# A change to a kernel

A Trainium2 kernel in raw Bass for eight cores. Each change is traced through the code before it is run; then its result is given, and at the end why.

## The inputs

The reference program's inputs, by name, type and shape, before any split over the cores:

~~~text
L0_attn_hidden_states: float32 [8, 2048, 1024]
L0_attn_Wq: float32 [256, 1024]
L0_attn_Wk: float32 [256, 1024]
L0_attn_Wv: float32 [1024, 1024]
L0_attn_Wo: float32 [1024, 1024]
L0_attn_g_weight: float32 [64]
L0_ffn_W1: float32 [4096, 1024]
L0_ffn_b1: float32 [4096]
L0_ffn_W2: float32 [1024, 4096]
L0_ffn_b2: float32 [1024]
~~~

## The kernel

This version passes the check below. Parts that the changes do not touch are left out, as marked.

~~~python
import contextlib
import math
import numpy as np
import concourse.bass as bass
import concourse.mybir as mybir
from concourse.bass_utils import run_bass_kernel_spmd
F32 = mybir.dt.float32
BF16 = mybir.dt.bfloat16
AF = mybir.ActivationFunctionType
ALU = mybir.AluOpType
AX = mybir.AxisListType.X
T = 2048
D = 1024
E = 64
FF = 4096
NT = 16
KD = 8
NI = 32
NJ = 32
SC = 1.0 / math.sqrt(32.0)
BI = 4.0 / math.sqrt(32.0)
KB = 1024
SBUF_BASE = 16512
EMPTIED_BY = {"q": "D", "k": "D", "v": "A", "kx": "A", "qfa": "A", "qfb": "A",
              "qf1": "AD", "th": "D", "wo0": "D", "wo1": "D"}
TH_SLOT = 28
N_SETUP = 29
def unit_table():
    order = [("q", 0), ("k", 0), ("v", 0), ("kx", 0), ("qfa", 0), ("qfb", 0),
             ("qf1", 0)]
    for i in range(NI):
        if i + 1 < NI:
            order += [("v", i + 1), ("kx", i + 1), ("qfa", i + 1),
                      ("qfb", i + 1), ("qf1", i + 1)]
        if i % 4 == 2 and i // 4 < 7:
            order += [("q", i // 4 + 1), ("k", i // 4 + 1)]
        if i == TH_SLOT:
            order += [("th", 0)]
        if i >= 18:
            order += [("wo0", i - 2), ("wo1", i - 2)]
    order += [("wo0", 30), ("wo1", 30), ("wo0", 31), ("wo1", 31)]
    return order
UNITS = unit_table()
UID = {u: n for n, u in enumerate(UNITS)}
A_DONE = []
D_DONE = []
# ... lines 47 to 49 left out
LOADS = [("a1", n) for n in range(16)] + [("t1", n) for n in range(3)]
# ... lines 51 to 54 left out
LOADS += [("t2", n) for n in range(3, 16)]
LID = {x: n for n, x in enumerate(LOADS)}
STG = [n % 2 for n in range(len(LOADS))]
STG[LID[("t2", 14)]] = 1
STG[LID[("t2", 15)]] = 1
ORD = [STG[:n + 1].count(STG[n]) for n in range(len(LOADS))]
A1_SLOTS = [6, 8, 10, 12, 14] + list(range(16, 27))
def updates(i):
    return i + 1 if i < 15 else i
def pair_of(g):
    if g < 4:
        return ("SS", "ST")[g % 2]
    return ("Y", "W", "SS", "ST")[g % 4]
def build_program():
    nc = bass.Bass("TRN2", target_bir_lowering=False)
    x_d = nc.dram_tensor("x", [T, D], F32, kind="ExternalInput").ap()
    wqk_d = nc.dram_tensor("wqk", [2, 128, KD, 256], F32, kind="ExternalInput").ap()
    wv_d = nc.dram_tensor("wv", [2, 128, KD, 512], F32, kind="ExternalInput").ap()
    wo_d = nc.dram_tensor("wo", [128, KD, D], F32, kind="ExternalInput").ap()
    g_d = nc.dram_tensor("g128", [128, 1], F32, kind="ExternalInput").ap()
    w1_d = nc.dram_tensor("w1r", [16, 128, 2048], F32, kind="ExternalInput").ap()
    b1_d = nc.dram_tensor("b1r", [128, 32], F32, kind="ExternalInput").ap()
    w2_d = nc.dram_tensor("w2r", [16, 128, 2048], F32, kind="ExternalInput").ap()
    b2_d = nc.dram_tensor("b2r", [1, D], F32, kind="ExternalInput").ap()
    out_d = nc.dram_tensor("out", [T, D], F32, kind="ExternalOutput").ap()
    res_scr = nc.dram_tensor("res_scr", [T, D], F32, kind="Internal").ap()
    def at(name, shape, dt, off_kb):
        return nc.alloc_sbuf_tensor_at(name, shape, dt,
                                       offset=SBUF_BASE + int(off_kb * KB))
    xnT = at("xnT", [128, NT, KD, 128], BF16, 0)
# ... lines 85 to 95 left out
    res = at("res", [128, 2, 512], F32, 32)
    osb = at("osb", [128, 2, 512], F32, 36)
    xre = at("xre", [128, 2, D], F32, 60)
    rst = at("rst", [128, 2, D], F32, 68)
    wqk = at("wqk_sb", [128, 2, KD, 256], BF16, 76)
    wv = at("wv_sb", [128, 2, KD, 512], BF16, 84)
    xr = at("xr", [128, 3, D], F32, 100)
    xn_tm = at("xn_tm", [128, 2, D], BF16, 112)
    wo = at("wo_sb", [128, KD, D], BF16, 100)
    yT = at("yT", [128, NT, KD, 128], BF16, 116)
    qblk = at("qblk", [128, 2, 8, 512], BF16, 148)
    qT = at("qT", [128, 2, 512], BF16, 164)
    kT = at("kT", [128, 2, 512], BF16, 166)
    v = at("v", [128, 2, 512], BF16, 168)
    kx = at("kx", [128, 2, 8, 64], BF16, 170)
    kf0 = at("kf0", [128, 2, 8, 8, 16], BF16, 172)
    kf1 = at("kf1", [128, 2, 2, 128], BF16, 176)
    qf0 = at("qf0", [128, 2, 8, 128], BF16, 177)
    qf1 = at("qf1", [128, 2, 2, 128], BF16, 181)
    Am = at("Am", [128, 2, 8, 128], BF16, 182)
    st0 = at("st0", [128, 2, 512], BF16, 186)
# ... lines 117 to 119 left out
    L0 = at("L0", [128, 8, 8, 16], BF16, 194)
    L1 = at("L1", [128, 2, 128], BF16, 196)
    KX = at("KX", [128, 8, 64], BF16, 196.5)
    tril = at("tril", [128, 128], BF16, 197.5)
    tril05 = at("tril05", [128, 128], BF16, 197.75)
    tio = at("tio", [128, 8, 16], F32, 198)
    Ix = at("Ix", [128, 8, 25], BF16, 198.5)
    Bh = at("Bh", [128, 8], F32, 199)
    mio = at("mio", [128, 2, 4], F32, 199.25)
    mtmp = at("mtmp", [128, 4], F32, 199.5)
    m1 = at("m1", [128, 4], F32, 199.75)
    C_G, C_EPS, C_BI, C_Z, C_O = 0, 1, 2, 3, 4
    C_S1, C_S2, C_TH, C_T1, C_T1N, C_T2, C_T2N = 5, 6, 7, 8, 9, 10, 11
    C_A1, C_A2 = 16, 32
    C_B1 = 48
    C_ST = 80
    C_MV = 104
    C_SD = 108
    C_RC = 110
    C_SS = 112
    C_SR = 128
    C_RI = 144
    C_ONES = 256
    def cc(col, n=1):
        return consts[:, col:col + n]
    nc.const_aps.register(F32, 0.0, cc(C_Z))
    nc.const_aps.register(F32, 1.0, cc(C_O))
    pSS = nc.alloc_psum_tensor("pSS", [128, 1024], F32)
    pST = nc.alloc_psum_tensor("pST", [128, 1024], F32)
    pY = nc.alloc_psum_tensor("pY", [128, 1024], F32)
    pW = nc.alloc_psum_tensor("pW", [128, 1024], F32)
    PAIR = {"SS": pSS, "ST": pST, "Y": pY, "W": pW}
    def out_bank(n):
        t = (pY, pY, pW, pW, pSS, pSS, pST, pST)[n % 8]
        return t[:, 512 * (n % 2):512 * (n % 2) + 512]
    def work_bank(u):
        return pW[:, 512 * (u % 2):512 * (u % 2) + 512]
    ctx = contextlib.ExitStack()
    def S(name):
        return ctx.enter_context(nc.semaphore(name))
    class Ring:
        def __init__(self, name, k):
            self.s = [S(f"{name}{n}") for n in range(k)]
        def inc(self, dma, i):
            dma.then_inc(self.s[i % len(self.s)], 16)
        def wait_done(self, e, i):
            e.wait_ge(self.s[i % len(self.s)], 16 * (i // len(self.s) + 1))
    dC = S("dC"); dB2 = S("dB2"); dX = Ring("dX", 3); dXT = Ring("dXT", 2)
    dQK = [S("dQK0"), S("dQK1")]; dV = [S("dV0"), S("dV1")]; dWO = S("dWO")
    dQB = S("dQB"); dYT = Ring("dYT", 2); dXR = Ring("dXR", 2)
    dRS = Ring("dRS", 2); dRL = Ring("dRL", 2); dO = Ring("dO", 2)
    dL = [S("dL0"), S("dL1")]
    sIO = S("sIO"); sSU = S("sSU")
    sLB = S("sLB"); sLA = S("sLA"); sLS = S("sLS"); sLR = S("sLR"); sXN = S("sXN")
    pS = S("pS"); pWU = S("pWU"); pYD = S("pYD"); pU = S("pU"); pH = S("pH")
    pTH = S("pTH"); pO = S("pO")
    aSQ = S("aSQ"); aW = S("aW"); aYS = S("aYS"); aRS = S("aRS"); aS0 = S("aS0")
    sA1 = S("sA1"); sA2 = S("sA2"); aG = S("aG")
    dMK = S("dMK"); dW = S("dW"); dKF = S("dKF"); dRD = S("dRD"); dRC = S("dRC")
    dNM = S("dNM"); dS1 = S("dS1"); sTR = S("sTR"); sTH = S("sTH"); sTC = S("sTC")
    sWOG = S("sWOG"); sT1 = S("sT1"); sT2 = S("sT2"); sTA = S("sTA")
    dRB = S("dRB"); dOE = S("dOE")
    def load_done(e, key):
        n = LID[key]
        e.wait_ge(dL[STG[n]], 16 * ORD[n])
    def unit_filled(e, key):
        e.wait_ge(pWU, UID[key] + 1)
    def unit_emptied(e, u):
        kind = UNITS[u][0]
        if "A" in EMPTIED_BY[kind]:
            e.wait_ge(aW, A_DONE[u])
        if "D" in EMPTIED_BY[kind]:
            e.wait_ge(dW, D_DONE[u])
    def ln_tiles(i):
        if i == 0:
            return (5, 6)
        if i <= 9:
            return (i + 6,)
        return ()
    def sync_stream(e):
        e.dma_start(out=cc(C_G), in_=g_d).then_inc(dC, 16)
        e.dma_start(out=consts[:, C_B1:C_B1 + 32], in_=b1_d).then_inc(dC, 16)
        for t in range(3):
            dX.inc(e.dma_start(out=xr[:, t, :], in_=x_d[t * 128:(t + 1) * 128, :]), t)
        def xn_out(t):
            e.wait_ge(sXN, t + 1)
            if t >= 2:
                dXT.wait_done(e, t - 2)
            dXT.inc(e.dma_start(
                out=xnT[:, t, :, :],
                in_=xn_tm[:, t % 2, :].rearrange("p (b i) -> p b i", b=KD, i=128),
                transpose=True), t)
            if t + 3 < NT:
                dX.inc(e.dma_start(out=xr[:, t % 3, :],
                                   in_=x_d[(t + 3) * 128:(t + 4) * 128, :]), t + 3)
        def q_blocks(B):
            e.wait_ge(dW, D_DONE[UID[("q", B)]])
            for h in range(8):
                e.dma_start(out=qblk[16 * h:16 * h + 16, B % 2, h, :],
                            in_=qT[16 * h:16 * h + 16, B % 2, :]).then_inc(dQB, 16)
        def y_out(i):
            e.wait_ge(dNM, i + 1)
            if i >= 2:
                dYT.wait_done(e, i - 2)
            dYT.inc(e.dma_start(
                out=yT[:, i % 16, 4 * (i // 16):4 * (i // 16) + 4, :],
                in_=ytm[:, i % 2, :].rearrange("p (b i) -> p b i", b=4, i=128),
                transpose=True), i)
        def x_again(c):
            if c >= 2:
                e.wait_ge(dW, D_DONE[UID[("wo1", 16 + c - 2)]])
            dXR.inc(e.dma_start(out=xre[:, c % 2, :],
                                in_=x_d[c * 128:(c + 1) * 128, :]), c)
        def res_out(c):
            e.wait_ge(dW, D_DONE[UID[("wo1", 16 + c)]])
            dRS.inc(e.dma_start(out=res_scr[c * 128:(c + 1) * 128, :],
                                in_=rst[:, c % 2, :]), c)
        for t in range(4):
            xn_out(t)
        q_blocks(0)
        xn_out(4)
        for i in range(NI):
            if i >= 1:
                y_out(i - 1)
            for t in ln_tiles(i):
                xn_out(t)
            if i % 4 == 2 and i // 4 < 7:
                q_blocks(i // 4 + 1)
            if i == 16:
                x_again(0)
# ... lines 250 to 256 left out
        def res_in(n):
            t, dh = (n % 16), n // 16
            if n >= 2:
                e.wait_ge(dOE, n - 1)
            dRL.inc(e.dma_start(out=res[:, n % 2, :],
                                in_=res_scr[t * 128:(t + 1) * 128,
                                            dh * 512:(dh + 1) * 512]), n)
        def final_out(n):
            t, dh = (n % 16), n // 16
            e.wait_ge(dOE, n + 1)
            dO.inc(e.dma_start(out=out_d[t * 128:(t + 1) * 128,
                                         dh * 512:(dh + 1) * 512],
                               in_=osb[:, n % 2, :]), n)
# ... lines 270 to 280 left out
    def gp_stream(e):
        e.dma_start(out=wqk[:, 0, :, :], in_=wqk_d[0]).then_inc(dQK[0], 16)
        e.iota(tio[:].rearrange("p a b -> p (a b)"), [[1, 128]], base=0,
               channel_multiplier=-1,
               allow_small_or_imprecise_dtypes=True).then_inc(sIO, 1)
        e.iota(mio[:, 0, :], [[-8, 4]], base=0, channel_multiplier=1,
               allow_small_or_imprecise_dtypes=True).then_inc(sIO, 1)
        e.iota(mio[:, 1, :], [[-16, 4]], base=-64, channel_multiplier=1,
               allow_small_or_imprecise_dtypes=True).then_inc(sIO, 1)
        e.dma_start(out=wv[:, 0, :, :], in_=wv_d[0]).then_inc(dV[0], 16)
        e.dma_start(out=wqk[:, 1, :, :], in_=wqk_d[1]).then_inc(dQK[1], 16)
        e.dma_start(out=wv[:, 1, :, :], in_=wv_d[1]).then_inc(dV[1], 16)
        e.dma_start(out=b2bc[:], in_=b2_d.broadcast_to([128, D])).then_inc(dB2, 16)
        for n, (kind, u) in enumerate(LOADS):
            if kind == "a1" and u == 6:
                e.wait_ge(sXN, NT)
                dXT.wait_done(e, NT - 2)
                dXT.wait_done(e, NT - 1)
                e.dma_start(out=wo[:], in_=wo_d).then_inc(dWO, 16)
            before = [m for m in range(n) if STG[m] == STG[n]]
            if before:
                was, wu = LOADS[before[-1]]
                done = {"a1": sA1, "a2": sA2, "t1": sT1, "t2": sT2}[was]
                e.wait_ge(done, wu + 1)
            src = w1_d[u] if kind in ("a1", "t1") else w2_d[u]
            e.dma_start(out=stg[:, STG[n], :], in_=src).then_inc(dL[STG[n]], 16)
    def vec_stream(e):
        su = [0]
        def pub(ins):
            su[0] += 1
            ins.then_inc(sSU, 1)
        def fence():
            e.wait_ge(sSU, su[0])
        pub(e.memset(cc(C_EPS), 1e-5))
        pub(e.memset(cc(C_BI), BI))
        pub(e.memset(cc(C_Z), 0.0))
        pub(e.memset(cc(C_O), 1.0))
        pub(e.memset(consts[:, C_ONES:C_ONES + 128], 1.0))
        pub(e.memset(qblk[:].rearrange("p a h t -> p (a h t)").bitcast(F32), 0.0))
        pub(e.memset(L1[:], 0.0))
        pub(e.memset(kf1[:], 0.0))
        pub(e.memset(qf1[32:64], 0.0))
        pub(e.memset(m1[:], 0.0))
        fence()
        pub(e.memset(kf1[:, :, :, 32:33], 1.0))
        pub(e.memset(qf1[32:33], 1.0))
        pub(e.memset(m1[32:33], 1.0))
        e.wait_ge(sIO, 3)
        t2 = tio[:].rearrange("p a b -> p (a b)")
        pub(e.tensor_single_scalar(tril[:], t2, 0.0, ALU.is_ge))
        pub(e.tensor_scalar(tril05[:], t2, 0.0, 0.5, ALU.is_ge, ALU.mult))
        pub(e.tensor_single_scalar(Ix[:, :, 0:16], tio[:], 0.0, ALU.is_equal))
        pub(e.tensor_single_scalar(Ix[:, :, 16:25], tio[:, :, 0:9], 0.0,
                                   ALU.is_equal))
        pub(e.tensor_scalar(mtmp[0:32], mio[0:32, 0, :], 0.0, 1.0 / 32, ALU.is_ge,
                            ALU.mult))
        pub(e.tensor_scalar(mtmp[64:128], mio[64:128, 1, :], 0.0, 0.25, ALU.is_ge,
                            ALU.mult))
        fence()
        pub(e.scalar_tensor_tensor(m1[0:32], mio[0:32, 0, :], 7.0, mtmp[0:32],
                                   ALU.is_le, ALU.mult))
        pub(e.scalar_tensor_tensor(m1[64:128], mio[64:128, 1, :], 15.0, mtmp[64:128],
                                   ALU.is_le, ALU.mult))
# ... lines 344 to 358 left out
        pub(e.tensor_copy(
            bass.AP(L1[:].tensor, L1[:].offset + 64,
                    [list(L1[:].ap[0]), [128, 2], [16, 4], [1, 16]]),
            bass.AP(Ix[:].tensor, Ix[:].offset,
                    [list(Ix[:].ap[0]), [100, 2], [25, 4], [1, 16]])))
        pub(e.tensor_copy(KX[:, :, 0:24], Ix[:, :, 0:24]))
        pub(e.tensor_copy(KX[:, :, 24:48], Ix[:, :, 1:25]))
        fence()
        pub(e.scalar_tensor_tensor(KX[:, :, 48:64], Ix[:, :, 0:16], 2.0,
                                   Bh[:].unsqueeze(2).broadcast_to([128, 8, 16]),
                                   ALU.mult, ALU.subtract))
        assert su[0] == N_SETUP
        def ln_a(t):
            dX.wait_done(e, t)
            s6 = C_ST + 12 * (t % 2)
            e.bn_stats(cc(s6, 6), xr[:, t % 3, 0:512]).then_inc(sLB, 1)
            e.bn_stats(cc(s6 + 6, 6), xr[:, t % 3, 512:1024]).then_inc(sLB, 1)
            e.wait_ge(sLB, 2 * t + 2)
            e.bn_aggr(cc(C_MV + 2 * (t % 2), 2), cc(s6, 12)).then_inc(sLA, 1)
        def ln_b(t):
            e.wait_ge(sLS, t + 1)
            e.reciprocal(cc(C_RC + t % 2), cc(C_SD + t % 2)).then_inc(sLR, 1)
            if t >= 2:
                dXT.wait_done(e, t - 2)
            e.wait_ge(sLR, t + 1)
            e.tensor_scalar(xn_tm[:, t % 2, :], xr[:, t % 3, :],
                            cc(C_MV + 2 * (t % 2)), cc(C_RC + t % 2),
                            ALU.subtract, ALU.mult).then_inc(sXN, 1)
        def empty_qk(kind, B):
            u = UID[(kind, B)]
            unit_filled(e, (kind, B))
            dst = qT if kind == "q" else kT
            e.tensor_copy(dst[:, B % 2, :], work_bank(u)).then_inc(dW, 1)
        def features_k(i):
            b = i % 2
            e.wait_ge(aW, A_DONE[UID[("kx", i)]])
            k16 = kx[:, b, :, 0:16]
            p0 = list(k16.ap[0])
            e.tensor_tensor(kf0[:, b, :, 0, :], k16, kx[:, b, :, 48:64], ALU.mult)
            e.tensor_tensor(
                kf0[:, b, :, 2:8:2, :],
# ... lines 400 to 414 left out
            e.tensor_copy(
                bass.AP(o1.tensor, o1.offset + 64, [q1, [128, 2], [16, 4], [1, 16]]),
                bass.AP(k16.tensor, k16.offset, [p0, [256, 2], [64, 4], [1, 16]])
            ).then_inc(dKF, 1)
        def raw_q(i):
            u = UID[("qf1", i)]
            unit_filled(e, ("qf1", i))
            e.tensor_copy(qf1[64:128, i % 2, :, :],
                          work_bank(u)[64:128, 0:256].rearrange(
                              "p (g f) -> p g f", g=2, f=128)).then_inc(dW, 1)
        def rms_and_scale(i):
            b = i % 2
            e.wait_ge(aRS, i + 1)
            ri = cc(C_RI + 8 * b, 8)
            e.reciprocal(ri, cc(C_SR + 8 * b, 8)).then_inc(dRC, 1)
            if i >= 2:
                dYT.wait_done(e, i - 2)
            e.wait_ge(dRC, i + 1)
            e.tensor_tensor(
                ytm[:, b, :].rearrange("p (h f) -> p h f", h=8, f=E),
                pY[:, 512 * b:512 * b + 512].rearrange("p (h f) -> p h f", h=8, f=E),
                ri.unsqueeze(2).broadcast_to([128, 8, E]), ALU.mult).then_inc(dNM, 1)
        def empty_wo(i):
            c = i - 16
            for dh in range(2):
                key = (f"wo{dh}", i)
                unit_filled(e, key)
                if dh == 0:
                    dXR.wait_done(e, c)
                    if c >= 2:
                        dRS.wait_done(e, c - 2)
                sl = slice(dh * 512, dh * 512 + 512)
                e.tensor_tensor(rst[:, c % 2, sl], work_bank(UID[key]),
                                xre[:, c % 2, sl], ALU.add).then_inc(dW, 1)
        def threshold(src, n, col):
            e.tensor_scalar(cc(C_TH), src, 1.0 / (FF * D), 1e-8, ALU.mult,
                            ALU.max).then_inc(sTH, 1)
            e.wait_ge(sTH, n + 1)
            e.tensor_scalar(cc(col), cc(C_TH), 0.5, None, ALU.mult).then_inc(sTC, 1)
            e.tensor_scalar(cc(col + 1), cc(C_TH), -0.5, None,
                            ALU.mult).then_inc(sTC, 1)
            e.wait_ge(sTC, 2 * n + 2)
        tern = [0]
        def ternary(dst, key, col, done):
            load_done(e, key)
            src = stg[:, STG[LID[key]], :]
            e.tensor_single_scalar(dst, src, cc(col + 1), ALU.is_lt).then_inc(sTA, 1)
            tern[0] += 1
            e.wait_ge(sTA, tern[0])
            e.scalar_tensor_tensor(dst, src, cc(col), dst, ALU.is_gt,
                                   ALU.subtract).then_inc(done, 1)
        def ternary1(u):
            if u >= 3:
                e.wait_ge(pH, 4 * (u - 2))
            s = (2 * u) % 6
            ternary(w1t[:, s:s + 2, :, :].rearrange("p s k f -> p (s k f)"),
                    ("t1", u), C_T1, sT1)
        def ternary2(u):
            if u == 0:
                for c in (14, 15):
                    dRS.wait_done(e, c)
            if u >= 4:
                e.wait_ge(pH, {4: 56, 5: 60}.get(u, 64))
            if u == 15:
                e.wait_ge(pO, 16)
            ternary(w2t[u][:].rearrange("p j f -> p (j f)"), ("t2", u), C_T2, sT2)
        ln_a(0)
        ln_a(1)
        ln_b(0)
        ln_b(1)
        ln_a(2)
        ln_a(3)
        ln_b(2)
        ln_b(3)
        empty_qk("q", 0)
        empty_qk("k", 0)
        ln_a(4)
        ln_b(4)
        features_k(0)
        raw_q(0)
        for i in range(NI):
            B = i // 4
            b = i % 2
            e.wait_ge(aSQ, i + 1)
            e.tensor_tensor(Am[:, b, :, :], Am[:, b, :, :],
                            tril[:].unsqueeze(1).broadcast_to([128, 8, 128]),
                            ALU.mult).then_inc(dMK, 1)
            for t in ln_tiles(i):
                ln_a(t)
# ... lines 504 to 509 left out
            if i + 1 < NI:
                raw_q(i + 1)
            e.wait_ge(aYS, i + 1)
            e.tensor_reduce(cc(C_SS + 8 * b, 8),
                            ysq[:, b, :].rearrange("p (h f) -> p h f", h=8, f=E),
                            AX, ALU.add).then_inc(dRD, 1)
            if i % 16 < 15:
                e.wait_ge(pU, updates(i))
                e.tensor_tensor(
                    st1[:, (i + 1) % 2, :, :].rearrange("p g (j f) -> p g j f",
                                                        j=4, f=E),
                    pST[:, 512:1024].rearrange("p (g j f) -> p g j f", g=2, j=4, f=E),
                    m1[:].unsqueeze(1).unsqueeze(3).broadcast_to([128, 2, 4, E]),
                    ALU.mult).then_inc(dS1, 1)
            if i % 4 == 2 and B < 7:
                empty_qk("q", B + 1)
                empty_qk("k", B + 1)
            if i == 14:
                e.wait_ge(dWO, 16)
                e.wait_ge(dC, 32)
                for k in range(KD):
                    e.tensor_scalar(wo[:, k, :], wo[:, k, :], cc(C_G), None,
                                    ALU.mult).then_inc(sWOG, 1)
            if i == TH_SLOT - 1:
                e.wait_ge(sA1, 16)
                e.tensor_reduce(cc(C_S1), cc(C_A1, 16), AX, ALU.add).then_inc(sTR, 1)
            if i == TH_SLOT:
                unit_filled(e, ("th", 0))
                th = work_bank(UID[("th", 0)])[:, 0:1]
                e.tensor_copy(cc(C_S1), th).then_inc(dW, 1)
                e.wait_ge(dW, D_DONE[UID[("th", 0)]])
                threshold(cc(C_S1), 0, C_T1)
            if i >= 18:
# ... lines 543 to 555 left out
        e.tensor_reduce(cc(C_S2), cc(C_A2, 16), AX, ALU.add).then_inc(sTR, 1)
        e.wait_ge(pTH, 1)
        threshold(pY[:, 0:1], 1, C_T2)
        ternary1(12)
# ... lines 560 to 565 left out
        for u in range(3, 15):
            ternary2(u)
        e.wait_ge(dB2, 16)
        for n in range(32):
            dh = n // 16
# ... lines 571 to 573 left out
            e.tensor_tensor(res[:, n % 2, :], res[:, n % 2, :],
                            b2bc[:, dh * 512:dh * 512 + 512], ALU.add).then_inc(dRB, 1)
            e.wait_ge(pO, n + 1)
            if n >= 2:
                dO.wait_done(e, n - 2)
            e.wait_ge(dRB, n + 1)
            e.tensor_tensor(osb[:, n % 2, :], out_bank(n), res[:, n % 2, :],
                            ALU.add).then_inc(dOE, 1)
    def sca_stream(e):
        e.wait_ge(sSU, 4)
        def ln_sqrt(t):
            e.wait_ge(sLA, t + 1)
            e.activation(cc(C_SD + t % 2), cc(C_MV + 2 * (t % 2) + 1), AF.Sqrt,
                         bias=cc(C_EPS)).then_inc(sLS, 1)
        def empty_v(i):
            unit_filled(e, ("v", i))
            e.copy(v[:, i % 2, :], work_bank(UID[("v", i)])).then_inc(aW, 1)
        def empty_kx(i):
            unit_filled(e, ("kx", i))
            e.copy(kx[:, i % 2, :, :].rearrange("p h f -> p (h f)"),
                   work_bank(UID[("kx", i)])).then_inc(aW, 1)
        def features_q(i, half):
            key = (("qfa", "qfb")[half], i)
            unit_filled(e, key)
            e.activation(
                qf0[:, i % 2, 4 * half:4 * half + 4, :].rearrange("p h f -> p (h f)"),
                work_bank(UID[key]), AF.Square).then_inc(aW, 1)
        def features_q1(i):
            unit_filled(e, ("qf1", i))
            e.activation(
                qf1[0:32, i % 2, :, :].rearrange("p g f -> p (g f)"),
                work_bank(UID[("qf1", i)])[0:32, 0:256], AF.Square).then_inc(aW, 1)
        def rms_sqrt(i):
            e.wait_ge(dRD, i + 1)
            e.activation(cc(C_SR + 8 * (i % 2), 8), cc(C_SS + 8 * (i % 2), 8), AF.Sqrt,
                         scale=1.0 / E, bias=cc(C_EPS)).then_inc(aRS, 1)
        def abs_sum(key, col, done):
            load_done(e, key)
            buf = stg[:, STG[LID[key]], :]
            e.activation(buf, buf, AF.Abs, accum_out=cc(col)).then_inc(done, 1)
        for t in range(4):
            ln_sqrt(t)
        empty_v(0)
        ln_sqrt(4)
        empty_kx(0)
        features_q(0, 0)
        features_q(0, 1)
        features_q1(0)
        for i in range(NI):
            b = i % 2
            e.wait_ge(pS, i + 1)
            e.activation(Am[:, b, :, :].rearrange("p h f -> p (h f)"), pSS[:],
                         AF.Square, bias=cc(C_BI), scale=SC).then_inc(aSQ, 1)
            if i >= 1:
                rms_sqrt(i - 1)
# ... lines 629 to 637 left out
            e.activation(ysq[:, b, :], pY[:, 512 * b:512 * b + 512],
                         AF.Square).then_inc(aYS, 1)
            if i % 16 < 15:
                e.wait_ge(pU, updates(i))
                e.mul(st0[:, (i + 1) % 2, :], pST[:, 0:512], 1.0 / 32).then_inc(aS0, 1)
            if i + 1 < NI:
                features_q1(i + 1)
# ... lines 645 to 647 left out
        rms_sqrt(31)
        e.wait_ge(dC, 32)
        for j in range(NJ):
            for p in range(2):
# ... lines 652 to 657 left out
    def ten_stream(e):
        def free_bank(u):
            if u >= 2:
                unit_emptied(e, u - 2)
        def proj_qk(kind, B):
            u = UID[(kind, B)]
            hf, b = B // 4, B % 4
            free_bank(u)
            if kind == "q":
                e.wait_ge(dQK[hf], 16)
                for t in range(4 * b, 4 * b + 4):
                    dXT.wait_done(e, t)
            o = 0 if kind == "q" else 128
            for kd in range(KD):
                mm = e.matmul(work_bank(u), wqk[:, hf, kd, o:o + 128],
                              xnT[:, 4 * b:4 * b + 4, kd, :],
                              start=(kd == 0), stop=(kd == KD - 1))
            mm.then_inc(pWU, 1)
        def proj_v(i):
            u = UID[("v", i)]
            hf, c = i // 16, i % 16
            free_bank(u)
            e.wait_ge(dV[hf], 16)
            dXT.wait_done(e, c)
            for kd in range(KD):
                mm = e.matmul(work_bank(u), xnT[:, c, kd, :], wv[:, hf, kd, :],
                              start=(kd == 0), stop=(kd == KD - 1))
            mm.then_inc(pWU, 1)
        def spread_k(i):
            u = UID[("kx", i)]
            B, c4 = i // 4, i % 4
            free_bank(u)
            e.wait_ge(dW, D_DONE[UID[("k", B)]])
            e.matmul(work_bank(u), kT[:, B % 2, 128 * c4:128 * c4 + 128],
                     KX[:].rearrange("p h f -> p (h f)"),
                     start=True, stop=True).then_inc(pWU, 1)
        def spread_q(i, half):
            key = (("qfa", "qfb")[half], i)
            u = UID[key]
            B, c4 = i // 4, i % 4
            free_bank(u)
            e.wait_ge(dW, D_DONE[UID[("q", B)]])
            for h in range(4):
                mm = e.matmul(work_bank(u)[:, 128 * h:128 * h + 128],
                              L0[:, 4 * half + h, :, :].rearrange("p o i -> p (o i)"),
                              qT[:, B % 2, 128 * c4:128 * c4 + 128],
                              start=True, stop=True)
            mm.then_inc(pWU, 1)
        def spread_q1(i):
            u = UID[("qf1", i)]
            B, c4 = i // 4, i % 4
            free_bank(u)
            for g in range(2):
                mm = e.matmul(work_bank(u)[:, 128 * g:128 * g + 128], L1[:, g, :],
                              qT[:, B % 2, 128 * c4:128 * c4 + 128],
                              start=True, stop=True)
            mm.then_inc(pWU, 1)
        def scores(i):
            B, c4 = i // 4, i % 4
            if c4 == 0:
                e.wait_ge(dQB, 128 * (B + 1))
                e.wait_ge(dW, D_DONE[UID[("k", B)]])
            if i >= 1:
                e.wait_ge(aSQ, i)
            for n in range(2):
                mm = e.matmul(pSS[:, 512 * n:512 * n + 512],
                              kT[:, B % 2, 128 * c4:128 * c4 + 128],
                              qblk[:, B % 2, 4 * n:4 * n + 4,
                                   128 * c4:128 * c4 + 128],
                              start=True, stop=True)
            mm.then_inc(pS, 1)
        def y_before(i):
            b = i % 2
# ... lines 731 to 738 left out
            unit_emptied(e, UID[("qf1", i)])
            e.wait_ge(aS0, updates(i - 1))
            e.wait_ge(dS1, updates(i - 1))
            for g in range(2):
# ... lines 743 to 749 left out
        def y_within(i):
            b = i % 2
            yb = pY[:, 512 * b:512 * b + 512]
            e.wait_ge(dMK, i + 1)
            for h in range(8):
                mm = e.matmul(yb[:, E * h:E * h + E], Am[:, b, h, :],
                              v[:, b, E * h:E * h + E], start=False, stop=True,
                              skip_group_check=True)
            mm.then_inc(pYD, 1)
        def update(i):
            b = i % 2
            first = i % 16 == 0
            e.wait_ge(dKF, i + 1)
            for h in range(8):
                e.matmul(pST[:, E * h:E * h + E],
# ... lines 765 to 767 left out
            for g in range(2):
                mm = e.matmul(pST[:, 512 + 256 * g:768 + 256 * g], kf1[:, b, g, :],
                              v[:, b, 256 * g:256 * g + 256],
                              start=(first and g == 0), stop=True,
                              skip_group_check=True)
            mm.then_inc(pU, 1)
        def proj_out(i, dh):
            u = UID[(f"wo{dh}", i)]
            c = i - 16
            free_bank(u)
            if dh == 0:
                dYT.wait_done(e, i)
                e.wait_ge(sWOG, KD)
            for k in range(KD):
                mm = e.matmul(work_bank(u), yT[:, c, k, :],
                              wo[:, k, 512 * dh:512 * dh + 512],
                              start=(k == 0), stop=(k == KD - 1))
            mm.then_inc(pWU, 1)
        proj_qk("q", 0)
        proj_qk("k", 0)
        proj_v(0)
        e.wait_ge(sSU, N_SETUP)
        spread_k(0)
        spread_q(0, 0)
        spread_q(0, 1)
        spread_q1(0)
        for i in range(NI):
# ... lines 795 to 812 left out
            if i == TH_SLOT:
# ... lines 814 to 816 left out
                e.matmul(work_bank(u)[:, 0:1], consts[:, C_ONES:C_ONES + 128],
                         cc(C_S1), start=True, stop=True).then_inc(pWU, 1)
            if i >= 18:
                proj_out(i - 2, 0)
                proj_out(i - 2, 1)
        def up(j):
            e.wait_ge(sT1, j // 2 + 1)
            for p in range(2):
# ... lines 825 to 833 left out
                if j == 20 and p == 0:
                    e.wait_ge(sTR, 2)
                    e.matmul(pY[:, 0:1], consts[:, C_ONES:C_ONES + 128], cc(C_S2),
                             start=True, stop=True).then_inc(pTH, 1)
                    e.wait_ge(sTH, 2)
                ps = PAIR[pair_of(g)]
                for half in range(2):
                    tb = 2 * p + half
                    for kd in range(KD):
                        mm = e.matmul(ps[:, 512 * half:512 * half + 512],
                                      w1t[:, j % 6, kd, :],
                                      xnT[:, 4 * tb:4 * tb + 4, kd, :],
                                      start=(kd == 0), stop=(kd == KD - 1))
                mm.then_inc(pH, 1)
        up(0)
        proj_out(30, 0)
# ... lines 850 to 855 left out
        def down_free(n):
            if n < 8:
                e.wait_ge(aG, 61 + n // 2)
            else:
                e.wait_ge(dOE, n - 7)
        def down(n, j):
            t, dh = n % 16, n // 16
            return e.matmul(out_bank(n), hT[:, j, 128 * t:128 * t + 128],
                            w2t[8 * dh + j // 4][:, j % 4, :],
                            start=(j == 0), stop=(j == NJ - 1))
        for dh in range(2):
            n0 = 16 * dh
            for j in range(NJ):
                if j % 4 == 0:
                    e.wait_ge(sT2, 8 * dh + j // 4 + 1)
                for n in range(n0, n0 + 8):
# ... lines 872 to 874 left out
                    if j == NJ - 1:
                        mm.then_inc(pO, 1)
            for n in range(n0 + 8, n0 + 16):
                down_free(n)
                for j in range(NJ):
                    mm = down(n, j)
                mm.then_inc(pO, 1)
    with ctx:
        with nc.Block() as block:
# ... lines 884 to 889 left out
def kernel(L0_attn_hidden_states, L0_attn_Wq, L0_attn_Wk, L0_attn_Wv,
           L0_attn_Wo, L0_attn_g_weight, L0_ffn_W1, L0_ffn_b1, L0_ffn_W2,
           L0_ffn_b2):
    def f32(a):
        return np.asarray(a, dtype=np.float32)
    def packed(a):
        return np.ascontiguousarray(a)
# ... lines 897 to 902 left out
    g128 = packed(np.tile(f32(L0_attn_g_weight), 2).reshape(128, 1))
# ... lines 904 to 918 left out
~~~

## The check

Each version is built for the chip and then run in the instruction-level simulator with its race detector on. The run must end, and the outputs must be finite and agree with the reference within bounds. A version can fail by a data race, a semaphore race, a deadlock, NaN or inf, wrong values, a read of memory that it has not written, or a refusal by the build. The simulator fills memory that was never written with NaN and refuses most reads of bytes that still belong to an earlier tile. The race detector takes semaphore waits and drains, with what follows from them, as order. Queue order serves between TensorE's matmuls and transposes, except in the row-tile case below; on another engine it does not order a compute instruction's write after an earlier compute instruction's read, whatever the distance. It also counts as data races, when nothing orders them, two engines on one PSUM bank and 32-partition quadrant, reads included; two matmuls from different row tiles of one tiling mode into one bank and quadrant; and two Pool instructions in which different Q7 cores both read or both write the same 16 partitions, the cores being counted from each operand's start partition. A wait on an engine's compute instruction covers its earlier compute instructions. Most reads of SBUF or PSUM bytes last written under another tensor's name are refused, padding included.

## Change 1, to the kernel above

~~~diff
--- before.py
+++ after.py
@@ -24,7 +24,8 @@
 EMPTIED_BY = {"q": "D", "k": "D", "v": "A", "kx": "A", "qfa": "A", "qfb": "A",
               "qf1": "AD", "th": "D", "wo0": "D", "wo1": "D"}
 TH_SLOT = 28
-N_SETUP = 29
+N_FIRST = 8
+N_SETUP = 27
 def unit_table():
     order = [("q", 0), ("k", 0), ("v", 0), ("kx", 0), ("qfa", 0), ("qfb", 0),
              ("qf1", 0)]
@@ -58,6 +59,7 @@
 STG[LID[("t2", 14)]] = 1
 STG[LID[("t2", 15)]] = 1
 ORD = [STG[:n + 1].count(STG[n]) for n in range(len(LOADS))]
+T_PE = 4
 A1_SLOTS = [6, 8, 10, 12, 14] + list(range(16, 27))
 def updates(i):
     return i + 1 if i < 15 else i
@@ -99,8 +101,12 @@
     rst = at("rst", [128, 2, D], F32, 68)
     wqk = at("wqk_sb", [128, 2, KD, 256], BF16, 76)
     wv = at("wv_sb", [128, 2, KD, 512], BF16, 84)
-    xr = at("xr", [128, 3, D], F32, 100)
-    xn_tm = at("xn_tm", [128, 2, D], BF16, 112)
+    xr = at("xr", [128, 4, D], F32, 60)
+    xn_tm = at("xn_tm", [128, 2, D], BF16, 200)
+    ident = at("ident", [128, 128], BF16, 48)
+    hio = at("hio", [128, 8], F32, 48.25)
+    htmp = at("htmp", [128, 8], F32, 48.5)
+    hmask = at("hmask", [128, 8], F32, 48.75)
     wo = at("wo_sb", [128, KD, D], BF16, 100)
     yT = at("yT", [128, NT, KD, 128], BF16, 116)
     qblk = at("qblk", [128, 2, 8, 512], BF16, 148)
@@ -128,7 +134,7 @@
     mio = at("mio", [128, 2, 4], F32, 199.25)
     mtmp = at("mtmp", [128, 4], F32, 199.5)
     m1 = at("m1", [128, 4], F32, 199.75)
-    C_G, C_EPS, C_BI, C_Z, C_O = 0, 1, 2, 3, 4
+    C_G, C_EPS, C_BI, C_Z, C_O, C_J = 0, 1, 2, 3, 4, 12
     C_S1, C_S2, C_TH, C_T1, C_T1N, C_T2, C_T2N = 5, 6, 7, 8, 9, 10, 11
     C_A1, C_A2 = 16, 32
     C_B1 = 48
@@ -164,18 +170,18 @@
             dma.then_inc(self.s[i % len(self.s)], 16)
         def wait_done(self, e, i):
             e.wait_ge(self.s[i % len(self.s)], 16 * (i // len(self.s) + 1))
-    dC = S("dC"); dB2 = S("dB2"); dX = Ring("dX", 3); dXT = Ring("dXT", 2)
+    dC = S("dC"); dB2 = S("dB2"); dX = Ring("dX", 4); dXT = Ring("dXT", 2)
     dQK = [S("dQK0"), S("dQK1")]; dV = [S("dV0"), S("dV1")]; dWO = S("dWO")
     dQB = S("dQB"); dYT = Ring("dYT", 2); dXR = Ring("dXR", 2)
     dRS = Ring("dRS", 2); dRL = Ring("dRL", 2); dO = Ring("dO", 2)
     dL = [S("dL0"), S("dL1")]
-    sIO = S("sIO"); sSU = S("sSU")
+    sIO = S("sIO"); sMS = S("sMS"); sSU = S("sSU")
     sLB = S("sLB"); sLA = S("sLA"); sLS = S("sLS"); sLR = S("sLR"); sXN = S("sXN")
     pS = S("pS"); pWU = S("pWU"); pYD = S("pYD"); pU = S("pU"); pH = S("pH")
-    pTH = S("pTH"); pO = S("pO")
-    aSQ = S("aSQ"); aW = S("aW"); aYS = S("aYS"); aRS = S("aRS"); aS0 = S("aS0")
+    pTH = S("pTH"); pO = S("pO"); pT = S("pT")
+    aT = S("aT"); aSQ = S("aSQ"); aW = S("aW"); aYS = S("aYS"); aRS = S("aRS"); aS0 = S("aS0")
     sA1 = S("sA1"); sA2 = S("sA2"); aG = S("aG")
-    dMK = S("dMK"); dW = S("dW"); dKF = S("dKF"); dRD = S("dRD"); dRC = S("dRC")
+    dQM = S("dQM"); dMK = S("dMK"); dW = S("dW"); dKF = S("dKF"); dRD = S("dRD"); dRC = S("dRC")
     dNM = S("dNM"); dS1 = S("dS1"); sTR = S("sTR"); sTH = S("sTH"); sTC = S("sTC")
     sWOG = S("sWOG"); sT1 = S("sT1"); sT2 = S("sT2"); sTA = S("sTA")
     dRB = S("dRB"); dOE = S("dOE")
@@ -190,6 +196,12 @@
             e.wait_ge(aW, A_DONE[u])
         if "D" in EMPTIED_BY[kind]:
             e.wait_ge(dW, D_DONE[u])
+    TURN = (pW, pSS, pST, pY)
+    def turned(e, t):
+        if t < T_PE:
+            e.wait_ge(aT, t + 1)
+        else:
+            dXT.wait_done(e, t - T_PE)
     def ln_tiles(i):
         if i == 0:
             return (5, 6)
@@ -197,21 +209,24 @@
             return (i + 6,)
         return ()
     def sync_stream(e):
+        def x_in(t):
+            dX.inc(e.dma_start(out=xr[:, t % 4, :],
+                               in_=x_d[t * 128:(t + 1) * 128, :]), t)
+        def xn_out(t):
+            e.wait_ge(sXN, t + 1)
+            if t >= T_PE:
+                if t >= T_PE + 2:
+                    dXT.wait_done(e, t - T_PE - 2)
+                dXT.inc(e.dma_start(
+                    out=xnT[:, t, :, :],
+                    in_=xn_tm[:, t % 2, :].rearrange("p (b i) -> p b i", b=KD, i=128),
+                    transpose=True), t - T_PE)
+            if t + 4 < NT:
+                x_in(t + 4)
+        for t in range(4):
+            x_in(t)
         e.dma_start(out=cc(C_G), in_=g_d).then_inc(dC, 16)
         e.dma_start(out=consts[:, C_B1:C_B1 + 32], in_=b1_d).then_inc(dC, 16)
-        for t in range(3):
-            dX.inc(e.dma_start(out=xr[:, t, :], in_=x_d[t * 128:(t + 1) * 128, :]), t)
-        def xn_out(t):
-            e.wait_ge(sXN, t + 1)
-            if t >= 2:
-                dXT.wait_done(e, t - 2)
-            dXT.inc(e.dma_start(
-                out=xnT[:, t, :, :],
-                in_=xn_tm[:, t % 2, :].rearrange("p (b i) -> p b i", b=KD, i=128),
-                transpose=True), t)
-            if t + 3 < NT:
-                dX.inc(e.dma_start(out=xr[:, t % 3, :],
-                                   in_=x_d[(t + 3) * 128:(t + 4) * 128, :]), t + 3)
         def q_blocks(B):
             e.wait_ge(dW, D_DONE[UID[("q", B)]])
             for h in range(8):
@@ -234,10 +249,8 @@
             e.wait_ge(dW, D_DONE[UID[("wo1", 16 + c)]])
             dRS.inc(e.dma_start(out=res_scr[c * 128:(c + 1) * 128, :],
                                 in_=rst[:, c % 2, :]), c)
-        for t in range(4):
+        for t in range(5):
             xn_out(t)
-        q_blocks(0)
-        xn_out(4)
         for i in range(NI):
             if i >= 1:
                 y_out(i - 1)
@@ -287,15 +300,25 @@
                allow_small_or_imprecise_dtypes=True).then_inc(sIO, 1)
         e.iota(mio[:, 1, :], [[-16, 4]], base=-64, channel_multiplier=1,
                allow_small_or_imprecise_dtypes=True).then_inc(sIO, 1)
+        e.iota(hio[:], [[-16, 8]], base=0, channel_multiplier=1,
+               allow_small_or_imprecise_dtypes=True).then_inc(sIO, 1)
+        e.memset(L1[:], 0.0).then_inc(sMS, 1)
+        e.memset(kf1[:], 0.0).then_inc(sMS, 1)
+        e.memset(qf1[:], 0.0).then_inc(sMS, 1)
+        e.memset(m1[:], 0.0).then_inc(sMS, 1)
+        e.memset(qblk[:, 1, :, :].rearrange("p h t -> p (h t)").bitcast(F32),
+                 0.0).then_inc(sMS, 1)
+        for t in range(4):
+            dX.wait_done(e, t)
         e.dma_start(out=wv[:, 0, :, :], in_=wv_d[0]).then_inc(dV[0], 16)
+        e.wait_ge(sXN, 8)
         e.dma_start(out=wqk[:, 1, :, :], in_=wqk_d[1]).then_inc(dQK[1], 16)
+        e.wait_ge(sXN, 10)
         e.dma_start(out=wv[:, 1, :, :], in_=wv_d[1]).then_inc(dV[1], 16)
         e.dma_start(out=b2bc[:], in_=b2_d.broadcast_to([128, D])).then_inc(dB2, 16)
         for n, (kind, u) in enumerate(LOADS):
-            if kind == "a1" and u == 6:
+            if kind == "a1" and u == 3:
                 e.wait_ge(sXN, NT)
-                dXT.wait_done(e, NT - 2)
-                dXT.wait_done(e, NT - 1)
                 e.dma_start(out=wo[:], in_=wo_d).then_inc(dWO, 16)
             before = [m for m in range(n) if STG[m] == STG[n]]
             if before:
@@ -311,22 +334,49 @@
             ins.then_inc(sSU, 1)
         def fence():
             e.wait_ge(sSU, su[0])
+        def ln_a(t):
+            dX.wait_done(e, t)
+            s6 = C_ST + 12 * (t % 2)
+            e.bn_stats(cc(s6, 6), xr[:, t % 4, 0:512]).then_inc(sLB, 1)
+            e.bn_stats(cc(s6 + 6, 6), xr[:, t % 4, 512:1024]).then_inc(sLB, 1)
+            e.wait_ge(sLB, 2 * t + 2)
+            e.bn_aggr(cc(C_MV + 2 * (t % 2), 2), cc(s6, 12)).then_inc(sLA, 1)
+        def ln_b(t):
+            e.wait_ge(sLS, t + 1)
+            e.reciprocal(cc(C_RC + t % 2), cc(C_SD + t % 2)).then_inc(sLR, 1)
+            if t >= T_PE + 2:
+                dXT.wait_done(e, t - T_PE - 2)
+            elif t >= 2:
+                e.wait_ge(pT, t - 1)
+            e.wait_ge(sLR, t + 1)
+            e.tensor_scalar(xn_tm[:, t % 2, :], xr[:, t % 4, :],
+                            cc(C_MV + 2 * (t % 2)), cc(C_RC + t % 2),
+                            ALU.subtract, ALU.mult).then_inc(sXN, 1)
         pub(e.memset(cc(C_EPS), 1e-5))
         pub(e.memset(cc(C_BI), BI))
         pub(e.memset(cc(C_Z), 0.0))
         pub(e.memset(cc(C_O), 1.0))
         pub(e.memset(consts[:, C_ONES:C_ONES + 128], 1.0))
-        pub(e.memset(qblk[:].rearrange("p a h t -> p (a h t)").bitcast(F32), 0.0))
-        pub(e.memset(L1[:], 0.0))
-        pub(e.memset(kf1[:], 0.0))
-        pub(e.memset(qf1[32:64], 0.0))
-        pub(e.memset(m1[:], 0.0))
+        e.wait_ge(sIO, 4)
+        pub(e.tensor_single_scalar(ident[:],
+                                   tio[:].rearrange("p a b -> p (a b)"), 0.0,
+                                   ALU.is_equal))
+        pub(e.tensor_single_scalar(htmp[:], hio[:], 0.0, ALU.is_ge))
         fence()
+        pub(e.scalar_tensor_tensor(hmask[:], hio[:], 15.0, htmp[:], ALU.is_le,
+                                   ALU.mult))
+        assert su[0] == N_FIRST
+        ln_a(0)
+        ln_b(0)
+        ln_a(1)
+        ln_b(1)
+        e.wait_ge(sMS, 5)
         pub(e.memset(kf1[:, :, :, 32:33], 1.0))
         pub(e.memset(qf1[32:33], 1.0))
         pub(e.memset(m1[32:33], 1.0))
-        e.wait_ge(sIO, 3)
         t2 = tio[:].rearrange("p a b -> p (a b)")
+        ln_a(2)
+        ln_b(2)
         pub(e.tensor_single_scalar(tril[:], t2, 0.0, ALU.is_ge))
         pub(e.tensor_scalar(tril05[:], t2, 0.0, 0.5, ALU.is_ge, ALU.mult))
         pub(e.tensor_single_scalar(Ix[:, :, 0:16], tio[:], 0.0, ALU.is_equal))
@@ -368,22 +418,8 @@
                                    Bh[:].unsqueeze(2).broadcast_to([128, 8, 16]),
                                    ALU.mult, ALU.subtract))
         assert su[0] == N_SETUP
-        def ln_a(t):
-            dX.wait_done(e, t)
-            s6 = C_ST + 12 * (t % 2)
-            e.bn_stats(cc(s6, 6), xr[:, t % 3, 0:512]).then_inc(sLB, 1)
-            e.bn_stats(cc(s6 + 6, 6), xr[:, t % 3, 512:1024]).then_inc(sLB, 1)
-            e.wait_ge(sLB, 2 * t + 2)
-            e.bn_aggr(cc(C_MV + 2 * (t % 2), 2), cc(s6, 12)).then_inc(sLA, 1)
-        def ln_b(t):
-            e.wait_ge(sLS, t + 1)
-            e.reciprocal(cc(C_RC + t % 2), cc(C_SD + t % 2)).then_inc(sLR, 1)
-            if t >= 2:
-                dXT.wait_done(e, t - 2)
-            e.wait_ge(sLR, t + 1)
-            e.tensor_scalar(xn_tm[:, t % 2, :], xr[:, t % 3, :],
-                            cc(C_MV + 2 * (t % 2)), cc(C_RC + t % 2),
-                            ALU.subtract, ALU.mult).then_inc(sXN, 1)
+        ln_a(3)
+        ln_b(3)
         def empty_qk(kind, B):
             u = UID[(kind, B)]
             unit_filled(e, (kind, B))
@@ -478,15 +514,11 @@
             if u == 15:
                 e.wait_ge(pO, 16)
             ternary(w2t[u][:].rearrange("p j f -> p (j f)"), ("t2", u), C_T2, sT2)
-        ln_a(0)
-        ln_a(1)
-        ln_b(0)
-        ln_b(1)
-        ln_a(2)
-        ln_a(3)
-        ln_b(2)
-        ln_b(3)
         empty_qk("q", 0)
+        e.wait_ge(dW, D_DONE[UID[("q", 0)]])
+        for h in range(8):
+            e.tensor_scalar(qblk[:, 0, h, :], qT[:, 0, :], hmask[:, h:h + 1], None,
+                            ALU.mult).then_inc(dQM, 1)
         empty_qk("k", 0)
         ln_a(4)
         ln_b(4)
@@ -524,10 +556,10 @@
             if i % 4 == 2 and B < 7:
                 empty_qk("q", B + 1)
                 empty_qk("k", B + 1)
-            if i == 14:
+            if i in (16, 17):
                 e.wait_ge(dWO, 16)
                 e.wait_ge(dC, 32)
-                for k in range(KD):
+                for k in range(4 * (i - 16), 4 * (i - 16) + 4):
                     e.tensor_scalar(wo[:, k, :], wo[:, k, :], cc(C_G), None,
                                     ALU.mult).then_inc(sWOG, 1)
             if i == TH_SLOT - 1:
@@ -581,6 +613,7 @@
                             ALU.add).then_inc(dOE, 1)
     def sca_stream(e):
         e.wait_ge(sSU, 4)
+        e.activation(cc(C_J), cc(C_Z), AF.Sqrt)
         def ln_sqrt(t):
             e.wait_ge(sLA, t + 1)
             e.activation(cc(C_SD + t % 2), cc(C_MV + 2 * (t % 2) + 1), AF.Sqrt,
@@ -611,8 +644,15 @@
             load_done(e, key)
             buf = stg[:, STG[LID[key]], :]
             e.activation(buf, buf, AF.Abs, accum_out=cc(col)).then_inc(done, 1)
-        for t in range(4):
+        def turn_out(t):
+            e.wait_ge(pT, t + 1)
+            e.copy(xnT[:, t, :, :].rearrange("p k f -> p (k f)"),
+                   TURN[t][:]).then_inc(aT, 1)
+        ln_sqrt(0)
+        for t in range(1, 4):
             ln_sqrt(t)
+            turn_out(t - 1)
+        turn_out(3)
         empty_v(0)
         ln_sqrt(4)
         empty_kx(0)
@@ -666,7 +706,7 @@
             if kind == "q":
                 e.wait_ge(dQK[hf], 16)
                 for t in range(4 * b, 4 * b + 4):
-                    dXT.wait_done(e, t)
+                    turned(e, t)
             o = 0 if kind == "q" else 128
             for kd in range(KD):
                 mm = e.matmul(work_bank(u), wqk[:, hf, kd, o:o + 128],
@@ -678,7 +718,7 @@
             hf, c = i // 16, i % 16
             free_bank(u)
             e.wait_ge(dV[hf], 16)
-            dXT.wait_done(e, c)
+            turned(e, c)
             for kd in range(KD):
                 mm = e.matmul(work_bank(u), xnT[:, c, kd, :], wv[:, hf, kd, :],
                               start=(kd == 0), stop=(kd == KD - 1))
@@ -715,7 +755,10 @@
         def scores(i):
             B, c4 = i // 4, i % 4
             if c4 == 0:
-                e.wait_ge(dQB, 128 * (B + 1))
+                if B == 0:
+                    e.wait_ge(dQM, 8)
+                else:
+                    e.wait_ge(dQB, 128 * B)
                 e.wait_ge(dW, D_DONE[UID[("k", B)]])
             if i >= 1:
                 e.wait_ge(aSQ, i)
@@ -783,6 +826,15 @@
                               wo[:, k, 512 * dh:512 * dh + 512],
                               start=(k == 0), stop=(k == KD - 1))
             mm.then_inc(pWU, 1)
+        e.wait_ge(sSU, N_FIRST)
+        for t in range(T_PE):
+            e.wait_ge(sXN, t + 1)
+            for kd in range(KD):
+                mm = e.matmul(TURN[t][:, 128 * kd:128 * kd + 128],
+                              xn_tm[:, t % 2, 128 * kd:128 * kd + 128], ident[:],
+                              start=True, stop=True)
+            mm.then_inc(pT, 1)
+        e.wait_ge(aT, 1)
         proj_qk("q", 0)
         proj_qk("k", 0)
         proj_v(0)
~~~

### Trace

1. Hunks, in order.
- Constants: `N_FIRST = 8`, `N_SETUP = 27`, `T_PE = 4`.
- SBUF: `xr` gets 4 slots at 60–76 KB, `xn_tm` moves to 200–204 KB, `ident`/`hio`/`htmp`/`hmask` sit at 48–49 KB, `C_J` is column 12.
- Semaphores: `dX` becomes a ring of 4; `sMS`, `pT`, `aT`, `dQM` are new.
- `TURN`, `turned`: tiles 0–3 wait on `aT`, later tiles on `dXT` index t−4.
- Sync: `x_in`; DMA transposes only for t ≥ 4; `q_blocks(0)` removed.
- Pool: iota `hio`, five memsets, new waits, `wo` load at a1 3 without the `dXT` waits.
- DVE: masks, LN 0–3 inside the setup, masked write of `qblk[:, 0]`, `wo` scaling at i = 16, 17.
- ACT: dummy Sqrt, `turn_out`.
- PE: `turned` in the projections, `scores` waits, four identity-matmul transposes.

2. Counts. Five memsets, `ident`, `htmp` and `hmask` make 8 = `N_FIRST`. The total is 29 − 5 + 3 = 27. `sIO` has four increments for a wait of 4, `sMS` five for 5, `dQM` eight for 8, and `sWOG` 4 + 4 for `KD`. All agree.

3. Space. `xn_tm` starts at 16512 + 204800 = 221312 = 32 × 6916, which is aligned for the DMA transpose. It ends at 225408, which is 3968 bytes below 229376. The allocations of `consts`, `b2bc`, `stg`, `w1t` and `hT` are left out, so their overlap with 48–49 KB and 200–204 KB cannot be checked. No printed tensor lies there, since `m1` ends at 199.77 KB.

4. Does `xr` collide with `xre` (60–68) and `rst` (68–76)? The last read of `xr` is `ln_b(15)`, which raises `sXN` to 16. Sync executes `e.wait_ge(sXN, t + 1)` in `xn_out(15)` at i = 9, before `x_again(0)` at i = 16. `rst` is first written in `empty_wo` behind `dXR.wait_done(e, c)`, whose DMA follows that same wait. Both names are written before they are read.

5. `xr` ring. `x_in(t + 4)` overwrites slot t % 4 after `sXN` ≥ t+1, which also covers the earlier `bn_stats`. t = 0 loads tile 4 (`dX0` to 32) and t = 11 loads tile 15 (`dX3` to 64). Can Pool's `dX.wait_done(e, t)` be met by a later DMA? `x_in(4)` issues only after DVE saw `dX0` at 16, so 16 always comes from `x_in(0)`.

6. New LN order on DVE, write after read.
- `bn_aggr(2)` rewrites `C_MV` slot 0, read by `ln_b(0)` and `ln_sqrt(0)`. `e.wait_ge(sLB, 2 * t + 2)` = 6 covers earlier DVE work, and `sLS` ≥ 1 covered ACT.
- `bn_stats(2)` over the input of `bn_aggr(0)` follows the wait `sLB` ≥ 4 in `ln_a(1)`.
- `reciprocal(2)` follows `sLB` ≥ 6.
- `ln_sqrt(2)` waits `sLA` ≥ 3, which is later than `reciprocal(0)`.

7. `xn_tm` reuse. Tiles 2, 3, 4, 5 wait `pT` ≥ 1, 2, 3, 4, the PE reads of tiles 0–3. Tile 6 waits `dXT` index 0, the transpose of tile 4. Tile 15 waits index 9, tile 13. `xn_out(6)` waits index 0 before issuing index 2 on the same semaphore, so one DMA is in flight per semaphore. `turned(e, 15)` waits index 11, `dXT1` ≥ 96, the sixth increment there.

8. PE transposes. `tio` is column − partition, so `ident` is the identity, and it is read behind `sSU` ≥ 8. The product `xn_tm[tok, feat].T @ ident` is [feat, tok] at columns 128·kd, matching `xnT[:, t, kd, :]`. The fp32 to bf16 copy is exact. Each matmul writes 128 columns inside one bank with `start=True`; the Trainium skill, "PSUM — Partial Sum Buffer", states that this clears the written-bits and not the data, so the four blocks of a bank survive.

9. PSUM bank conflicts. The four tiles use four different tensors, and `turn_out(t)` reads `TURN[t]` behind `pT` ≥ t+1. The first rewrite is `proj_qk("q", 0)` into `pW`, behind `turned` for t = 0..3, that is `aT` ≥ 4. Every later PE write to `pSS`, `pST` or `pY` comes after that wait.

10. Do leftover bits corrupt an accumulation? The upper bank of `pST` begins with `start=(first and g == 0)`, which clears its bits, so g = 1 overwrites. `scores` and the projections start their own groups. The opening matmuls of `pY` and of the lower bank of `pST` are in left-out lines of `y_before` and `update`.

11. `qblk`. `hio` is p − 16h, so `hmask` is 1 exactly on partitions 16h..16h+15. The eight `tensor_scalar` ops write all of slot 0 and give zeros off the block. They read `qT` behind the `dW` wait and `hmask` behind the later `fence()`. Slot 1 is zeroed by Pool; `q_blocks(1)` waits `dW`, raised by DVE after `e.wait_ge(sMS, 5)`. `dQB` reaches 128 at B = 1 and 896 at B = 7, matching `128 * B`. `q_blocks(2)` waits for q 2 to be emptied, which follows both the masked writes and the wait in `scores(4)`.

12. Pool memsets. All operands start at partition 0, so each Q7 core keeps its own 16 partitions. DVE's writes to `L1`, `kf1`, `qf1` and `m1` follow `sMS` ≥ 5. ACT's write to `qf1[0:32]` waits for a PE unit issued after `sSU` ≥ 27.

13. Dummy Sqrt. It reads `C_Z`, the third memset, behind `sSU` ≥ 4. It writes column 12, between `C_T2N` = 11 and `C_A1` = 16, which no printed line reads. The result is 0.

14. `wo`. The removed `dXT` waits guarded the old `xn_tm` at 112–116 KB; no printed tensor now shares 100–116 KB. The scaling waits `dWO` and `dC` ≥ 32, and `proj_out(16, 0)` at i = 18 waits `sWOG` ≥ 8, delivered at i = 17.

15. Progress.
- `ln_b(0)` gives `sXN` 1, then `pT` 1, which frees `ln_b(2)` and `turn_out(0)`.
- ACT alternates sqrt(t) and `turn_out(t − 1)`, each fed by earlier DVE work. `aT` 4 follows `ln_b(3)`.
- `wv[:, 0]` issues before Pool's `sXN` waits.
- `sXN` 8 and 10 arrive at i = 1 and 3. They gate `wqk[:, 1]` (needed at i = 14), `wv[:, 1]` and a1 0 (slot 6).
- a1 3 waits `sXN` 16 from i = 9, and its slot in `A1_SLOTS` is 12.
- `xn_out(4)` blocks Sync until `ln_b(4)`; tile 4 was loaded in `xn_out(0)`, and `scores(0)` no longer needs Sync.

No cycle forms.

16. Weighing. The printed lines show no unordered access, count mismatch or cycle. The riskiest new access is PE rewriting the `TURN` banks that ACT reads, closed by `turned(e, t)` in `proj_qk("q", 0)`. Next comes the reuse of `xn_tm`, closed by `e.wait_ge(pT, t - 1)`. The remaining doubt is the left-out layout around 48 KB and 200 KB. The version is expected to pass.

Verdict before the run: it passes the check (chance of passing: 82 in 100).

### Result

The version passed the check. It also gave the right result on a Trainium2 chip.

## Why change 1 passed

A near version failed with a data race:

~~~text
RaceCondition: Serialization hazard (Pool instruction with Q7 core 2 writing SBUF partitions 32-47 then Pool instruction with Q7 core 0 writing SBUF partitions 32-47): the earlier instruction is Pool instruction #11 and engine Pool is only synchronized with Pool instructions through #4 when the current instruction issues; two Q7 cores both reading, or both writing, the same 16 SBUF partitions at the same time can corrupt data and hang the Pool engine (seen on trn2 hardware). Make the Pool engine wait for the earlier instruction's completion before it issues the current one.
Earlier instruction:
[cut]
~~~

From that version to this one:

~~~diff
--- before.py
+++ after.py
@@ -305,5 +305,5 @@
         e.memset(L1[:], 0.0).then_inc(sMS, 1)
         e.memset(kf1[:], 0.0).then_inc(sMS, 1)
-        e.memset(qf1[32:64], 0.0).then_inc(sMS, 1)
+        e.memset(qf1[:], 0.0).then_inc(sMS, 1)
         e.memset(m1[:], 0.0).then_inc(sMS, 1)
         e.memset(qblk[:, 1, :, :].rearrange("p h t -> p (h t)").bitcast(F32),
~~~

The weakest place was the move of the zeroing memsets from VectorE to Pool. The five memsets follow one another with no wait between them. This holds because every operand starts at partition 0: `L1[:]`, `kf1[:]`, `qf1[:]`, `m1[:]`, `qblk[:, 1, :, :]`.

The rule comes from the check's description and the message: Q7 cores are counted from the operand's start partition, and two cores may not both write the same 16 partitions unordered. The near version has `e.memset(qf1[32:64], 0.0)`. It starts at 32, so core 0 writes partitions 32-47, which core 2 writes in an earlier full-height instruction. The message, as cut here, gives that instruction only as Pool #11; it is likely the `kf1` memset. With `e.memset(qf1[:], 0.0)`, core 2 writes 32-47 in both.

The original kernel also zeroes `qf1[32:64]`, but on VectorE, where this rule does not apply. The wider memset is harmless: `e.wait_ge(sMS, 5)` precedes VectorE's writes to `qf1`, and ScalarE's write follows a PE unit issued behind `e.wait_ge(sSU, N_SETUP)`.

The near version on a chip: not run.

The trace in hindsight. Step 12 decided it: all Pool operands start at partition 0, so each core keeps its 16 partitions. Step 16 ranked the `TURN` banks and `xn_tm` as riskiest and left Pool out, though the near version failed there. One detail of step 1 is wrong, without effect on the verdict: it puts LN 0–3 inside the setup, while `ln_a(3)` and `ln_b(3)` come after `assert su[0] == N_SETUP`. Steps 3 and 10 declared their reliance on left-out lines. The iteration numbers for `sXN` and the `A1_SLOTS` slots in step 15, and the `q_blocks(2)` ordering in step 11, also rested on left-out loop bodies without saying so. The pass in the check and the right result on the chip settle the doubts about the layout at 48 KB and 200 KB and about the opening matmuls of `pY` and `pST`.

To carry over. When memsets or other writes move to Pool, check the start partition of every operand: Pool instructions that write the same partitions from different start partitions count as a race unless a wait or an explicit drain on Pool orders them.
